# A change to a kernel

A Trainium2 kernel in Tile for eight cores. Each change is traced through the code before it is run; then its result is given, and at the end why.

## The inputs

From the reference program:

~~~python
kernel_name = 'mk_macaron_d2_jaxref_r8_34aa3e'
~~~

The reference program's inputs, by name, type and shape, before any split over the cores:

~~~text
L0_attn_x: bfloat16 [2, 2048, 128]
L0_attn_w_qkv: bfloat16 [128, 384]
L0_attn_b_qkv: bfloat16 [384]
L0_attn_w_o: bfloat16 [128, 128]
L0_attn_b_o: bfloat16 [128]
L0_ffn_Wg: bfloat16 [8, 128, 512]
L0_ffn_Wu: bfloat16 [8, 128, 512]
L0_ffn_Wd: bfloat16 [8, 512, 128]
L1_attn_Wq: bfloat16 [128, 512]
L1_attn_Wkv: bfloat16 [128, 128]
L1_attn_Wo: bfloat16 [512, 128]
L1_attn_norm_w: bfloat16 [128]
L1_attn_norm_b: bfloat16 [128]
L1_attn_out_norm_w: bfloat16 [128]
L1_attn_out_norm_b: bfloat16 [128]
L1_ffn_router_weight: bfloat16 [128, 16]
L1_ffn_gate_up_proj: bfloat16 [16, 128, 128]
L1_ffn_gate_up_proj_bias: bfloat16 [16, 128]
L1_ffn_down_proj: bfloat16 [16, 64, 128]
L1_ffn_down_proj_bias: bfloat16 [16, 128]
~~~

## The kernel

This version passes the check below. Parts that the changes do not touch are left out, as marked.

~~~python
import numpy as np
import ml_dtypes
import concourse.bass as bass
from concourse import mybir
from concourse.libnrt import (
    TRN2_NUM_CORES_PER_NODE,
    PhysicalAddress,
    get_dma_mask_from_physical,
    logical_to_physical_core_id,
)
from concourse.kernels.custom_comms.operand import DstId, remote_transfer
F32 = mybir.dt.float32
BF16 = mybir.dt.bfloat16
F16 = mybir.dt.float16
F32R = mybir.dt.float32r
U32 = mybir.dt.uint32
ACT = mybir.ActivationFunctionType
ALU = mybir.AluOpType
PSUM = bass.MemoryType.PSUM
NODE = TRN2_NUM_CORES_PER_NODE
P = 128
EPS = 1e-5
def input_shard_spec():
    return {"L0_attn_x": ("core_a", None, None)}
def _phys(arm, rank):
    chip_first = arm.logical - arm.logical % 8
    return logical_to_physical_core_id(chip_first + rank, arm.node_id_4 & 1, trn_type="TRN2")
def _split_engines(src, dsts, per):
    taken, out = 0, []
    for d in dsts:
        free = get_dma_mask_from_physical(src, d) & ~taken
        mine = [e for e in range(16) if free >> e & 1][:per]
        assert len(mine) == per
        m = sum(1 << e for e in mine)
        taken |= m
        out.append(m)
    return out
def kernel(tc, ins, outs):
    nc = tc.nc
    out = outs[0]
    x_in = ins["L0_attn_x"]
    T = 4
    HALF = [slice(0, 256), slice(256, 512)]
    LNEXP = "natural_log_exp_and_others"
    CLAMP = float(7 * 1.702 / (1 + np.exp(-7 * 1.702)))
    SAFE_LO, SAFE_HI = float(2.0 ** -60), float(2.0 ** 60)
    ENG = mybir.EngineType
    from contextlib import ExitStack
    es = ExitStack()
    with es:
        es.enter_context(tc.manual_schedule(engines={ENG.PE, ENG.Activation}))
        const = es.enter_context(tc.tile_pool(name="const", bufs=1))
        act = es.enter_context(tc.tile_pool(name="act", bufs=1))
        small = es.enter_context(tc.tile_pool(name="small", bufs=2))
        es0 = ExitStack()
        pa0 = es0.enter_context(tc.tile_pool(name="pa0", bufs=1))
        psm = es.enter_context(tc.tile_pool(name="psm", bufs=2, space=PSUM))
        def psum_stage(name, bufs=1):
            return tc.tile_pool(name=name, bufs=bufs, space=PSUM, reuse_waits="tile")
        def bank(pool, name, dt=F32, shape=(P, 512)):
            return pool.tile(list(shape), dt, name=name)
        def stile(pool, dt=F32, shape=(P, 2, 512)):
            return pool.tile(list(shape), dt, name="s")
        def mtile(dt=F32, shape=(P, 512)):
            return psm.tile(list(shape), dt, name="m")
        x_bf = const.tile([P, T, P], BF16, name="x_bf")
        s_idx = nc.sync.partition_id() % 4
        xv = x_in[0].rearrange("(p t s) f -> p t s f", t=4, s=4)
        nc.sync.dma_start(out=x_bf[:], in_=xv[:, :, bass.ds(s_idx, 1), :].rearrange("p t o f -> p t (o f)"))
        def inline(name, arr, eng, dt):
            d = nc.inline_tensor(arr, name=name + "_c")
            t = const.tile(list(arr.shape), dt, name=name)
            eng.dma_start(out=t[:], in_=d[:])
            return t
        identb = inline("identb", np.eye(P).astype(ml_dtypes.bfloat16), nc.scalar, BF16)
        center = inline("center", (np.eye(P) - 1.0 / P).astype(np.float32), nc.scalar, F32)
        def load(name, shape, ap, eng=None, dt=BF16):
            t = const.tile(shape, dt, name=name)
            (eng or nc.sync).dma_start(out=t[:], in_=ap)
            return t
        E0 = 8
        Wg = const.tile([P, E0, 512], F32R, name="Wg")
        Wu = const.tile([P, E0, 512], F32R, name="Wu")
        Wd = const.tile([P, E0, 4, P], F32R, name="Wd")
# ... lines 85 to 88 left out
        rows = const.tile([8, P], BF16, name="rows")
# ... lines 90 to 92 left out
        gub = load("gub", [8, 2 * P], ins["L1_ffn_gate_up_proj_bias"].rearrange("(k e) f -> k (e f)", e=2))
        ident = inline("ident", np.eye(P, dtype=np.float16), nc.sync, F16)
        ident32 = inline("ident32", np.eye(P, dtype=np.float32), nc.sync, F32)
        wqkv = load("wqkv", [P, 3 * P], ins["L0_attn_w_qkv"][:])
# ... lines 97 to 110 left out
        eps1 = const.tile([P, 1], F32, name="eps1")
        nc.vector.memset(eps1[:], EPS)
        eps2 = const.tile([P, 1], F32, name="eps2")
        nc.vector.memset(eps2[:], EPS * EPS)
        mean = const.tile([P, P], F32R, name="mean")
        nc.vector.memset(mean[:].bitcast(F32), 1.0 / P)
        wfill = const.tile([P, 256], BF16, name="wfill")
        nc.vector.memset(wfill[:], 0.0)
        hmask = const.tile([P, 2], F32, name="hmask")
# ... lines 120 to 122 left out
        onec = const.tile([P, 1], F32, name="onec")
        nc.vector.memset(onec[:], 1.0)
        oneb = const.tile([1, 1], BF16, name="oneb")
        nc.vector.memset(oneb[:], 1.0)
        bq_pad = const.tile([1, 2, 16, 32], BF16, name="bq_pad")
        nc.vector.memset(bq_pad[:], 0.0)
        nc.vector.tensor_copy(out=bq_pad[:, :, :, 0:8], in_=bqk[:])
        gub_de = const.tile([8, 2, P], BF16, name="gub_de")
        nc.vector.tensor_copy(out=gub_de[:], in_=gub[:].rearrange("k (f c) -> k c f", c=2))
        kv_w = 256 + T * 65
        kv = [const.tile([P, kv_w], F16, name=f"kv{i}") for i in range(4)]
        xr = const.tile([P, 8, T, P], BF16, name="xr")
        x_fin = const.tile([P, T, P], BF16, name="x_fin")
        wqp = pa0.tile([P, 2, 16, 32], F32R, name="wqp")
        wv = const.tile([P, P], F32R, name="wv")
        VP = pa0.tile([P, T, 2, 8 * 136], F32R, name="VP")
        wo_f = const.tile([P, P], F32, name="wo_f")
        wr_f = const.tile([P, 16], F32, name="wr_f")
        iota16 = const.tile([P, 16], F32, name="iota16")
        wq_dup = const.tile([P, 8, 2, 64], F16, name="wq_dup")
        wkv_h = const.tile([P, P], F16, name="wkv_h")
        dnb2 = const.tile([16, P], F16, name="dnb2")
        wo1c = const.tile([P, 4, P], F16, name="wo1c")
        wom = const.tile([P, 4], F32, name="wom")
        qk = pa0.tile([P, 2, 4, 512], F32R, name="qk")
        ok0 = const.tile([P, 1], F32, name="ok0")
        ok1 = const.tile([P, 1], F32, name="ok1")
        bad0 = const.tile([1, 1], mybir.dt.int32, name="bad0")
        bad1 = const.tile([1, 1], mybir.dt.int32, name="bad1")
        Sall = const.tile([P, 8, T], F32, name="Sall")
        xs = [const.tile([P, 512], F32, name=f"x{i}") for i in range(4)]
        xs = xs + xs[0:2]
        gp = nc.gpsimd
        gp.memset(wqp[:].bitcast(F32), 0.0)
# ... lines 157 to 170 left out
        bqk_col = const.tile([P, 8], F32, name="bqk_col")
        gub_col = const.tile([P, 2, 8], F32, name="gub_col")
        col = const.tile([P, 8], F32, name="col")
        BO, NW, NB, OW, OB = range(5)
        def setup_cols():
            pb = mtile(shape=(P, 32))
            for cg in range(8):
                nc.tensor.matmul(pb[:, cg:cg + 1], lhsT=bq_pad[0:1, cg // 4, 4 * (cg % 4):4 * (cg % 4) + 4, :].rearrange("o h d -> o (h d)"),
                                 rhs=oneb[0:1, 0:1], start=(cg == 0), stop=True, skip_group_check=True)
            for c in range(2):
                nc.tensor.matmul(pb[:, 8 + 8 * c:16 + 8 * c], lhsT=gub_de[:, c, :], rhs=identb[0:8, 0:8], start=False, stop=True, skip_group_check=True)
            nc.tensor.matmul(pb[:, 24:29], lhsT=rows[0:5, :], rhs=identb[0:5, 0:5], start=False, stop=True, skip_group_check=True)
            nc.vector.tensor_copy(out=bqk_col[:], in_=pb[:, 0:8])
            nc.vector.tensor_scalar(out=gub_col[:, 0, :], in0=pb[:, 8:16], scalar1=1.702, scalar2=None, op0=ALU.mult)
            nc.vector.tensor_scalar(out=gub_col[:, 1, :], in0=pb[:, 16:24], scalar1=1.0, scalar2=None, op0=ALU.add)
            nc.vector.tensor_copy(out=col[:, 0:5], in_=pb[:, 24:29])
        def setup_wo1():
            nc.vector.tensor_reduce(out=wom[:], in_=wo1[:], axis=mybir.AxisListType.X, op=ALU.add)
            nc.vector.tensor_scalar(out=wom[:], in0=wom[:], scalar1=1.0 / P, scalar2=None, op0=ALU.mult)
            for c in range(4):
                nc.vector.tensor_scalar(out=wo1c[:, c, :], in0=wo1[:, c, :], scalar1=wom[:, c:c + 1], scalar2=None, op0=ALU.subtract)
        def warm(n, w):
            for _ in range(n if w is not None else 0):
                nc.tensor.matmul(w[:, 0:256], lhsT=wfill[:, 0:P], rhs=wfill[:], start=True, stop=True)
        def rstd(ps, d, double=False, w=None):
            sq = act.tile([P, 512], F32R, name="sq")
            lv = act.tile([P, 512], F32, name="lv")
            rs = act.tile([P, 512], F32, name="rs")
            v = [bank(ps, "v0"), bank(ps, "v1")]
            for hh, c in enumerate(HALF):
                nc.scalar.activation(out=sq[:, c], in_=d[hh][:, 0:256], func=ACT.Square)
                warm(3 - 2 * hh, w)
                nc.tensor.matmul(v[hh][:, 0:256], lhsT=mean[:], rhs=sq[:, c], start=True, stop=True)
            warm(12, w)
            for hh, c in enumerate(HALF):
                if double:
                    nc.scalar.activation(out=lv[:, c], in_=v[hh][:, 0:256], func=ACT.Ln, bias=eps2[:], scale=1.0 + EPS)
                else:
                    nc.scalar.activation(out=lv[:, c], in_=v[hh][:, 0:256], func=ACT.Ln, bias=eps1[:])
                nc.scalar.activation(out=rs[:, c], in_=lv[:, c], func=ACT.Exp, scale=-0.5)
            return rs
        def ln(ps, xt, double=False, w=None):
            d = [bank(ps, "d0"), bank(ps, "d1")]
            warm(6, w)
            for hh, c in enumerate(HALF):
                nc.tensor.matmul(d[hh][:, 0:256], lhsT=center[:], rhs=xt[:, c], start=True, stop=True)
            return d, rstd(ps, d, double, w)
        def apply_rs(dst, d, rs):
            for hh, c in enumerate(HALF):
                nc.vector.tensor_tensor(out=dst[:, c], in0=d[hh][:, 0:256], in1=rs[:, c], op=ALU.mult)
        def flag(ok, bad, cnt=None):
            cnt = mtile(shape=(1, 1)) if cnt is None else cnt
            nc.tensor.matmul(cnt[:], lhsT=ok[:], rhs=onec[:], start=True, stop=True)
            nc.vector.tensor_scalar(out=bad[:], in0=cnt[:], scalar1=P - 0.5, scalar2=None, op0=ALU.is_lt)
        def ffn(x_old, x_new, hooks):
            with psum_stage("psl") as ps:
                d, rs = ln(ps, x_old, w=bank(ps, "e0"))
                nc.scalar.preload_act_table(ACT.Silu)
                xn = act.tile([P, 512], F32R, name="xn")
                apply_rs(xn, d, rs)
            with tc.tile_pool(name="sb_ffn", bufs=4) as sb, psum_stage("psf", 3) as ps:
                y = mtile()
                pend = []
                def down(k, h):
                    nc.tensor.matmul(y[:], lhsT=Wd[:, k // 4, k % 4, :], rhs=h[:], start=(k == 0), stop=(k == 31))
                for k in range(32):
                    e, j = k // 4, k % 4
                    g, u = bank(ps, "g"), bank(ps, "u")
                    nc.tensor.matmul(g[:], lhsT=Wg[:, e, j::4], rhs=xn[:], start=True, stop=True)
                    nc.tensor.matmul(u[:], lhsT=Wu[:, e, j::4], rhs=xn[:], start=True, stop=True)
                    sg = sb.tile([P, 512], F32, name="sg")
                    nc.scalar.activation(out=sg[:], in_=g[:], func=ACT.Silu)
                    h = sb.tile([P, 512], F32R, name="h")
                    nc.vector.tensor_tensor(out=h[:], in0=u[:], in1=sg[:], op=ALU.mult)
                    pend.append((k, h))
                    if len(pend) > 2:
                        down(*pend.pop(0))
                    if k in hooks:
                        hooks[k](ps)
                nc.scalar.preload_act_table_set(LNEXP)
                for p in pend:
                    down(*p)
                for c in HALF:
                    nc.vector.scalar_tensor_tensor(out=x_new[:, c], in0=y[:, c], scalar=0.5, in1=x_old[:, c], op0=ALU.mult, op1=ALU.add)
        SC0 = float(8 ** -0.5)
        def rows_of(hf):
            return slice(64 * hf, 64 * hf + 64), slice(64 - 64 * hf, 128 - 64 * hf)
        def attn0_out(aT, x_old, x_new):
            pp = [mtile(), mtile()]
            for hh, c in enumerate(HALF):
                nc.tensor.matmul(pp[hh][:, 0:256], lhsT=wo_f[:], rhs=aT[:, c], start=True, stop=True)
            for hh, c in enumerate(HALF):
                nc.vector.scalar_tensor_tensor(out=x_new[:, c], in0=pp[hh][:, 0:256], scalar=col[:, BO:BO + 1], in1=x_old[:, c], op0=ALU.add, op1=ALU.add)
        def attn0(x_old, x_new):
            with tc.tile_pool(name="sb_a", bufs=1) as sb, tc.tile_pool(name="sb_p", bufs=4) as sbp:
                psl = ExitStack()
                ps = psl.enter_context(psum_stage("psl"))
                e0 = bank(ps, "e0")
                d, rs = ln(ps, x_old, w=e0)
                xn = act.tile([P, 512], F32R, name="xn")
                apply_rs(xn, d, rs)
                def proj(g, pq):
                    for c in range(2):
                        nc.tensor.matmul(pq[c], lhsT=wqp[:, c, 4 * g:4 * g + 4, :].rearrange("p h d -> p (h d)"), rhs=xn[:], start=True, stop=True)
                    nc.vector.tensor_scalar(out=qk[:, 0, g, :], in0=pq[0], scalar1=bqk_col[:, g:g + 1], scalar2=None, op0=ALU.add)
                    if g == 0:
                        nc.scalar.activation(out=qk[:, 1, g, :], in_=pq[1], func=ACT.Identity, bias=bqk_col[:, 4 + g:5 + g])
                    else:
                        nc.vector.tensor_scalar(out=qk[:, 1, g, :], in0=pq[1], scalar1=bqk_col[:, 4 + g:5 + g], scalar2=None, op0=ALU.add)
                def vproj():
                    pv = mtile(shape=(P, T, P))
                    for t in range(T):
                        nc.tensor.matmul(pv[:, t, :], lhsT=xn[:, t * P:(t + 1) * P], rhs=wv[:], start=(t == 0), stop=True, skip_group_check=True)
                    for hf in range(2):
                        nc.vector.tensor_tensor(out=VP[:, :, hf, :].rearrange("p t (h w) -> p t h w", w=136)[:, :, :, 64 * hf:64 * hf + 8],
                                                in0=pv[:, :, 64 * hf:64 * hf + 64].rearrange("p t (h d) -> p t h d", h=8),
                                                in1=bv_bc[:, 64 * hf:64 * hf + 64].rearrange("p (h d) -> p h d", h=8).unsqueeze(1).to_broadcast([P, T, 8, 8]), op=ALU.add)
                aT = sb.tile([P, 512], F32, name="aT")
                R = sb.tile([P, 512], F32, name="R")
                ls = sb.tile([P, 512], F32, name="ls")
                units = [(g, t) for g in range(4) for t in range(T)]
                O = [None, None]
                def scores(g, t):
# ... lines 294 to 302 left out
                    for s in ss:
                        pt = sbp.tile([P, 2, 512], F32R, name="pt")
# ... lines 305 to 307 left out
                def pv_mm(g, t, pts):
                    hf = g // 2
                    if O[hf] is None:
                        O[hf] = mtile()
                    for a in range(2):
                        for jj in range(2):
                            hh = (g % 2) * 4 + 2 * a + jj
                            nc.tensor.matmul(O[hf][:], lhsT=VP[:, t, hf, 128 * hh:128 * hh + 128], rhs=pts[a][:, jj, :],
                                             start=(hh == 0 and t == 0), stop=(hh == 7 and t == 3))
                def norm(hf):
                    vr, sr = rows_of(hf)
                    if hf == 0:
                        nc.vector.reciprocal(out=R[vr, :], in_=O[hf][sr, :])
                        nc.vector.tensor_tensor(out=aT[vr, :], in0=O[hf][vr, :], in1=R[vr, :], op=ALU.mult)
                    else:
                        for c in HALF:
                            nc.scalar.activation(out=ls[vr, c], in_=O[hf][sr, c], func=ACT.Ln)
                            nc.scalar.activation(out=R[vr, c], in_=ls[vr, c], func=ACT.Exp, scale=-1.0)
                        for c in HALF:
                            nc.vector.tensor_tensor(out=aT[vr, c], in0=O[hf][vr, c], in1=R[vr, c], op=ALU.mult)
                proj(0, [e0[:], bank(ps, "e1")[:]])
                psl.close()
                ps = psl.enter_context(psum_stage("pss", 3))
                cur = scores(*units[0])
                vproj()
                for n, (g, t) in enumerate(units):
                    nxt = scores(*units[n + 1]) if n + 1 < len(units) else None
                    pv_mm(g, t, cur)
                    cur = nxt
                    if t == 1 and g < 3:
                        pq = stile(ps)
                        proj(g + 1, [pq[:, 0], pq[:, 1]])
# ... lines 340 to 344 left out
                norm(1)
                attn0_out(aT, x_old, x_new)
                okm = act.tile([P, 512], F32, name="xb")
                nc.gpsimd.tensor_scalar(out=okm[:], in0=R[:], scalar1=SAFE_LO, scalar2=None, op0=ALU.is_ge)
                okn = act.tile([P, 512], F32, name="on")
                nc.gpsimd.tensor_scalar(out=okn[:], in0=R[:], scalar1=SAFE_HI, scalar2=None, op0=ALU.is_le)
                nc.gpsimd.tensor_tensor(out=okm[:], in0=okm[:], in1=okn[:], op=ALU.mult)
                nc.vector.tensor_reduce(out=ok0[:], in_=okm[:], axis=mybir.AxisListType.X, op=ALU.min)
        def attn0_safe(x_old, x_new):
            with tc.tile_pool(name="sb_as", bufs=1) as sb, psum_stage("pss", 3) as ps:
                aT = sb.tile([P, 512], F32, name="aTs")
                nc.vector.memset(aT[:], 0.0)
                with tc.For_i(0, 2) as hf, tc.For_i(0, 2) as g2, tc.For_i(0, T) as t:
                    qs = sb.tile([P, P], F32R, name="qs")
                    nc.vector.tensor_copy(out=qs[:], in_=qk[:, 0, bass.ds(2 * hf + g2, 1), bass.ds(t * P, P)].rearrange("p o n -> p (o n)"))
                    ks = sb.tile([P, 512], F32R, name="ks")
                    nc.vector.tensor_copy(out=ks[:], in_=qk[:, 1, bass.ds(2 * hf + g2, 1), :].rearrange("p o n -> p (o n)"))
                    vs = sb.tile([P, T, 512], F32R, name="vs")
                    nc.vector.tensor_copy(out=vs[:], in_=VP[:, :, bass.ds(hf, 1), bass.ds(512 * g2, 512)].rearrange("p t o n -> p t (o n)"))
                    for j in range(4):
                        s = stile(ps)
                        nc.tensor.matmul(s[:, 0, :], lhsT=qs[32 * j:32 * j + 32, :],
                                         rhs=ks[32 * j:32 * j + 32, :], start=True, stop=True)
                        nm = small.tile([P, 1], F32, name="nm")
                        nc.vector.tensor_reduce(out=nm[:], in_=s[:, 0, :], axis=mybir.AxisListType.X, op=ALU.max)
                        nc.vector.tensor_scalar(out=nm[:], in0=nm[:], scalar1=-SC0, scalar2=None, op0=ALU.mult)
                        p = sb.tile([P, 512], F32, name="ps")
                        nc.scalar.activation(out=p[:], in_=s[:, 0, :], func=ACT.Exp, scale=SC0, bias=nm[:])
                        su = small.tile([P, 1], F32, name="su")
                        nc.vector.tensor_reduce(out=su[:], in_=p[:], axis=mybir.AxisListType.X, op=ALU.add)
                        nc.vector.reciprocal(out=su[:], in_=su[:])
                        nc.vector.tensor_scalar(out=p[:], in0=p[:], scalar1=su[:], scalar2=None, op0=ALU.mult)
                        for kt in range(T):
                            nc.tensor.transpose(s[:, 1, kt * P:(kt + 1) * P], p[:, kt * P:(kt + 1) * P], ident32[:])
                        pT = sb.tile([P, 512], F32R, name="pTs")
                        nc.vector.tensor_copy(out=pT[:], in_=s[:, 1, :])
                        O = mtile(shape=(P, P))
                        for kt in range(T):
                            nc.tensor.matmul(O[:], lhsT=vs[:, kt, P * j:P * j + P],
                                             rhs=pT[:, kt * P:(kt + 1) * P], start=(kt == 0), stop=(kt == 3))
                        nc.vector.scalar_tensor_tensor(out=aT[:, bass.ds(t * P, P)], in0=O[:], scalar=hmask[:, bass.ds(hf, 1)], in1=aT[:, bass.ds(t * P, P)],
                                                       op0=ALU.mult, op1=ALU.add)
                attn0_out(aT, x_old, x_new)
        def ffn_safe(x_old, x_new):
            with psum_stage("psl") as ps:
                d, rs = ln(ps, x_old)
                xn = act.tile([P, 512], F32R, name="xn")
                apply_rs(xn, d, rs)
            with tc.tile_pool(name="sb_ffn", bufs=2) as sb, psum_stage("psf", 3) as ps:
                acc = act.tile([P, 512], F32, name="on")
                nc.vector.memset(acc[:], 0.0)
                with tc.For_i(0, E0) as e:
                    y = mtile()
                    w3 = [sb.tile([P, 512], F32R, name=f"w{i}") for i in range(3)]
                    for i, W in enumerate([Wg[:], Wu[:], Wd[:].rearrange("p e j n -> p e (j n)")]):
                        nc.vector.tensor_copy(out=w3[i][:], in_=W[:, bass.ds(e, 1), :].rearrange("p o n -> p (o n)"))
                    for j in range(4):
                        g, u = bank(ps, "g"), bank(ps, "u")
                        nc.tensor.matmul(g[:], lhsT=w3[0][:, j::4], rhs=xn[:], start=True, stop=True)
                        nc.tensor.matmul(u[:], lhsT=w3[1][:, j::4], rhs=xn[:], start=True, stop=True)
                        sg = sb.tile([P, 512], F32, name="sg")
                        nc.scalar.activation(out=sg[:], in_=g[:], func=ACT.Silu)
                        h = sb.tile([P, 512], F32R, name="h")
                        nc.vector.tensor_tensor(out=h[:], in0=u[:], in1=sg[:], op=ALU.mult)
                        nc.tensor.matmul(y[:], lhsT=w3[2][:, j * P:(j + 1) * P], rhs=h[:], start=(j == 0), stop=(j == 3))
                    nc.vector.tensor_tensor(out=acc[:], in0=y[:], in1=acc[:], op=ALU.add)
                nc.vector.scalar_tensor_tensor(out=x_new[:], in0=acc[:], scalar=0.5, in1=x_old[:], op0=ALU.mult, op1=ALU.add)
        def route_logits(x32):
            lg = mtile(shape=(P, T, 16))
            for t in range(T):
                nc.tensor.matmul(lg[:, t, :], lhsT=x32[:, t * P:(t + 1) * P], rhs=wr_f[:], start=(t == 0), stop=True, skip_group_check=True)
            return lg
        def route(lg):
            mx = small.tile([P, T, 8], F32, name="mx")
            ix = small.tile([P, T, 8], U32, name="ix")
            dd = small.tile([P, T], F32, name="dd")
            th = small.tile([P, T], F32, name="th")
            ixf = small.tile([P, T, 2], F32, name="ixf")
            w = small.tile([P, T, 2], F32, name="w")
            eq = small.tile([P, 2, T, 16], F32, name="eq")
            sc = small.tile([P, T, 16], F16, name="sc")
# ... lines 426 to 441 left out
        def route_t(sc):
            pst = mtile(F16, (16, T, P))
            for t in range(T):
                nc.tensor.transpose(pst[:, t, :], sc[:, t, :], ident[:])
            scT = small.tile([16, T, P], F16, name="scT")
            nc.vector.tensor_copy(out=scT[:], in_=pst[:])
            return scT
        def moe_safe(x_old, x_new):
            with psum_stage("psl") as ps:
                d, rs = ln(ps, x_old)
                xh = act.tile([P, 512], F16, name="xh")
                x32 = act.tile([P, 512], F32, name="x32")
                apply_rs(xh, d, rs)
                apply_rs(x32, d, rs)
                scT = route_t(route(route_logits(x32)))
                y = mtile(shape=(P, T, P))
                for t in range(T):
                    nc.tensor.matmul(y[:, t, :], lhsT=x_old[:, t * P:(t + 1) * P], rhs=ident32[:], start=(t == 0), stop=False, skip_group_check=True)
                    nc.tensor.matmul(y[:, t, :], lhsT=scT[:, t, :], rhs=dnb2[:], start=False, stop=True, skip_group_check=True)
            with tc.tile_pool(name="sb_ms", bufs=1) as sb, psum_stage("psg", 2) as ps:
                acc = sb.tile([P, T, P], F32, name="macc")
                nc.vector.tensor_copy(out=acc[:], in_=y[:])
                guv = gu[:].rearrange("p (k e) f -> p k (e f)", e=2)
                with tc.For_i(0, 8) as k:
                    one = lambda ap: ap.rearrange("p o n -> p (o n)")
                    gb = [bank(ps, "g"), bank(ps, "u")]
                    for c in range(2):
                        nc.tensor.matmul(gb[c][:], lhsT=one(guv[:, bass.ds(k, 1), c::2]), rhs=xh[:], start=True, stop=True)
                    bg = small.tile([P, 2], F32, name="bg")
                    nc.vector.tensor_copy(out=bg[:], in_=one(gub_col[:, :, bass.ds(k, 1)]))
                    sg = sb.tile([P, 512], F16, name="sg_s")
                    nc.scalar.activation(out=sg[:], in_=gb[0][:], func=ACT.Silu, scale=1.702, bias=bg[:, 0:1])
                    ua = sb.tile([P, 512], F16, name="ua_s")
# ... lines 475 to 477 left out
                    nc.vector.tensor_tensor(out=ua[:], in0=ua[:], in1=sg[:], op=ALU.mult)
                    b = bank(ps, "b")
                    nc.tensor.matmul(b[:], lhsT=one(sel[:, bass.ds(k, 1), :]), rhs=scT[:], start=True, stop=True)
                    h = sb.tile([P, 512], F16, name="h_s")
                    nc.vector.tensor_tensor(out=h[:], in0=b[:], in1=ua[:], op=ALU.mult)
                    yk = mtile(shape=(P, T, P))
                    for t in range(T):
                        nc.tensor.matmul(yk[:, t, :], lhsT=h[:, t * P:(t + 1) * P], rhs=one(dn[:, bass.ds(k, 1), :]), start=(t == 0), stop=True, skip_group_check=True)
                    nc.vector.tensor_tensor(out=acc[:], in0=yk[:], in1=acc[:], op=ALU.add)
                nc.vector.tensor_copy(out=x_new[:], in_=acc[:])
        def moe(x_old, x_new, final, hooks):
            with tc.tile_pool(name="sb_m", bufs=3) as sb:
                psl = ExitStack()
                ps = psl.enter_context(psum_stage("psl"))
                d, rs = ln(ps, x_old, w=bank(ps, "e0"))
                nc.scalar.preload_act_table(ACT.Silu)
                xh = act.tile([P, 512], F16, name="xh")
                x32 = act.tile([P, 512], F32, name="x32")
# ... lines 496 to 500 left out
                def gate_up(k):
                    g = [bank(ps, "g"), bank(ps, "u")]
                    gk = gu[:, 2 * k:2 * k + 2, :].rearrange("p e f -> p (e f)")
                    nc.tensor.matmul(g[0][:], lhsT=gk[:, 0::2], rhs=xh[:], start=True, stop=True)
                    nc.tensor.matmul(g[1][:], lhsT=gk[:, 1::2], rhs=xh[:], start=True, stop=True)
                    return g
                def glu(k, g):
                    sg = sb.tile([P, 512], F16, name="sg")
                    nc.scalar.activation(out=sg[:], in_=g[0][:], func=ACT.Silu, scale=1.702, bias=gub_col[:, 0, k:k + 1])
                    ua = sb.tile([P, 512], F16, name="ua")
                    nc.scalar.activation(out=ua[:], in_=g[1][:], func=ACT.Identity, bias=gub_col[:, 1, k:k + 1])
                    ub = sb.tile([P, 512], F16, name="ub")
                    nc.vector.tensor_scalar(out=ub[:], in0=ua[:], scalar1=8.0, scalar2=-6.0, op0=ALU.min, op1=ALU.max)
                    sc_ = sb.tile([P, 512], F16, name="sgc")
                    nc.vector.tensor_scalar(out=sc_[:], in0=sg[:], scalar1=CLAMP, scalar2=None, op0=ALU.min)
                    r1 = sb.tile([P, 512], F16, name="r1")
                    (nc.gpsimd if k % 2 == 0 and k < 6 else nc.vector).tensor_tensor(out=r1[:], in0=ub[:], in1=sc_[:], op=ALU.mult)
                    return r1
                lg = route_logits(x32)
# ... lines 520 to 523 left out
                if final:
                    yy = [mtile(shape=(P, 2, P)), mtile(shape=(P, 2, P))]
                    yt = lambda t: yy[t // 2][:, t % 2, :]
                else:
                    y = mtile()
                if final:
                    for t in range(T):
                        nc.tensor.matmul(yt(t), lhsT=x_old[:, t * P:(t + 1) * P], rhs=ident32[:], start=(t % 2 == 0), stop=False, skip_group_check=True)
                        nc.tensor.matmul(yt(t), lhsT=scT[:, t, :], rhs=dnb2[:], start=False, stop=False, skip_group_check=True)
                else:
                    nc.tensor.matmul(y[:], lhsT=dnb2[:], rhs=scT[:], start=True, stop=False)
                def down(k, h):
                    if final:
                        for t in range(T):
                            nc.tensor.matmul(yt(t), lhsT=h[:, t * P:(t + 1) * P], rhs=dn[:, k, :], start=False, stop=(k == 7), skip_group_check=True)
                    else:
                        nc.tensor.matmul(y[:], lhsT=dn[:, k, :], rhs=h[:], start=False, stop=(k == 7))
                prev = None
                for k in range(8):
                    b = bank(ps, "b")
                    nc.tensor.matmul(b[:], lhsT=sel[:, k, :], rhs=scT[:], start=True, stop=True)
                    if k + 2 < 8:
# ... lines 546 to 548 left out
                    h = sb.tile([P, 512], F16, name="h")
# ... lines 550 to 552 left out
                    prev = (k, h)
                    if k in hooks:
                        hooks[k](ps)
                down(*prev)
                psl.close()
                if not final:
                    nc.scalar.preload_act_table_set(LNEXP)
                    for c_ in range(2):
                        nc.vector.tensor_tensor(out=x_new[:, HALF[c_]], in0=y[:, HALF[c_]], in1=x_old[:, HALF[c_]], op=ALU.add)
                else:
                    nc.scalar.copy(out=x_new[:, 0:2], in_=yy[0][:])
                    nc.vector.tensor_copy(out=x_new[:, 2:4], in_=yy[1][:])
        cc = es.enter_context(tc.collective(replica_groups=[list(range(8))], shared_outs=[kv[1][:], kv[2][:], kv[3][:], xr[:, 1:]], sems=5))
        def kview(i):
            return kv[i][:, 0:256].rearrange("p (a n) -> p a n", a=2)
        def vview(i):
            return kv[i][:, 256:kv_w].rearrange("p (t d) -> p t d", t=T)
        def head_norm(h, O, ao):
            rc = small.tile([P, T, 1], F32, name="rc")
            nc.vector.reciprocal(out=rc[:], in_=O[:, :, 64:65])
            nc.vector.tensor_tensor(out=ao[:, h // 2, :, 64 * (h % 2):64 * (h % 2) + 64], in0=O[:, :, 0:64], in1=rc[:].to_broadcast([P, T, 64]), op=ALU.mult)
        def head_tr(c, ao, aT):
            ptr = mtile(F16, (P, T, P))
            for qt in range(T):
                nc.tensor.transpose(ptr[:, qt, :], ao[:, c, qt, :], ident[:])
            nc.vector.tensor_copy(out=aT[:, c], in_=ptr[:])
        def out_proj(pp, c, aT):
            for hh in range(2):
                nc.tensor.matmul(pp[hh][:, 0:256], lhsT=wo1c[:, c, :], rhs=aT[:, c, 2 * hh:2 * hh + 2], start=(c == 0), stop=(c == 3))
        def attn1_out(ps, pp, x_old, x_new):
            xb = act.tile([P, 512], F32, name="xb")
            nc.gpsimd.tensor_scalar(out=xb[:], in0=x_old[:], scalar1=col[:, OB:OB + 1], scalar2=None, op0=ALU.add)
            rs = rstd(ps, pp)
            on = act.tile([P, 512], F32, name="on")
            for hh, c in enumerate(HALF):
                nc.vector.scalar_tensor_tensor(out=on[:, c], in0=pp[hh][:, 0:256], scalar=col[:, OW:OW + 1], in1=rs[:, c], op0=ALU.mult, op1=ALU.mult)
                nc.vector.tensor_tensor(out=x_new[:, c], in0=on[:, c], in1=xb[:, c], op=ALU.add)
        def attn1(x_old, x_new):
            with tc.tile_pool(name="sb_b", bufs=1) as sb, tc.tile_pool(name="sb_pb", bufs=5) as sbp:
                psl = ExitStack()
                ps = psl.enter_context(psum_stage("psl"))
                e0 = bank(ps, "e0")
                d, rs = ln(ps, x_old, double=True, w=e0)
                xw = act.tile([P, 512], F32, name="x32")
                xT = act.tile([P, T, P], F16, name="xh")
# ... lines 598 to 602 left out
                for r in range(2):
                    nc.tensor.matmul(pk[64 * r:64 * r + 64, 0:256], lhsT=wkv_h[:, 0:64], rhs=xTv[:, :, r, :], start=True, stop=True, skip_group_check=True)
                pvv = mtile(shape=(P, T, 64))
                for t in range(T):
                    nc.tensor.matmul(pvv[:, t, :], lhsT=xT[:, t, :], rhs=wkv_h[:, 64:128], start=(t == 0), stop=True, skip_group_check=True)
                nc.scalar.copy(out=kv[0][:, 0:256], in_=pk[:, 0:256])
                nc.gpsimd.memset(vview(0)[:, :, 64:65], 1.0)
                nc.vector.tensor_copy(out=vview(0)[:, :, 0:64], in_=pvv[:])
                def qproj(hp, pq):
                    for r in range(2):
                        nc.tensor.matmul(pq[r], lhsT=wq_dup[:, 2 * hp + r].rearrange("p r d -> p (r d)"), rhs=xT[:], start=True, stop=True)
                    if hp == 0:
                        nc.scalar.copy(out=qd[:, 0, :], in_=pq[0])
                        nc.vector.tensor_copy(out=qd[:, 1, :], in_=pq[1])
                    else:
                        for r in range(2):
                            nc.vector.tensor_copy(out=qd[:, 2 * hp + r, :], in_=pq[r])
                qproj(0, [e0[:], bank(ps, "e1")[:]])
                psl.close()
                ps = psl.enter_context(psum_stage("pss", 3))
# ... lines 623 to 638 left out
                ao = sb.tile([P, 4, T, P], F16, name="ao")
                aT = sb.tile([P, 4, T, P], F16, name="aT1")
# ... lines 641 to 645 left out
                NU = len(units)
                O = {}
                def scores(h, i, a):
                    s = stile(ps)
                    for r in range(2):
                        nc.tensor.matmul(s[:, r, :], lhsT=kview(i)[64 * r:64 * r + 64, a, :], rhs=qd[64 * r:64 * r + 64, h, :], start=True, stop=True)
                    pt = sbp.tile([P, 2, 512], BF16, name="pt1")
                    nc.scalar.activation(out=pt[:], in_=s[:], func=ACT.Exp, scale=0.125)
                    return pt
                pts = {0: scores(*units[0]), 1: scores(*units[1])}
                later = []
                for n, (h, i, a) in enumerate(units):
                    if n + 2 < NU:
                        pts[n + 2] = scores(*units[n + 2])
                    if h not in O:
                        O[h] = mtile(shape=(P, T, 65))
                    for r in range(2):
                        for qt in range(T):
                            nc.tensor.matmul(O[h][:, qt, :], lhsT=pts[n][:, r, qt * P:(qt + 1) * P], rhs=vview(i)[:, 2 * a + r, :],
                                             start=(i == 0 and a == 0 and r == 0 and qt == 0), stop=(i == 3 and a == 1 and r == 1), skip_group_check=True)
                    del pts[n]
                    if i == 3 and a == 1:
                        nc.vector.tensor_copy(out=Sall[:, h, :], in_=O[h][:, :, 64])
                        head_norm(h, O[h], ao)
                        if h % 2 == 1:
                            later.append((n + 2, h // 2))
                    while later and later[0][0] <= n:
                        head_tr(later.pop(0)[1], ao, aT)
                    if n in (3, 7, 11):
                        pq = stile(ps)
                        qproj((n + 1) // 4, [pq[:, 0], pq[:, 1]])
                psl.close()
                ps = psl.enter_context(psum_stage("psl"))
                pp = [bank(ps, "d0"), bank(ps, "d1")]
                for c in range(3):
                    out_proj(pp, c, aT)
                head_tr(3, ao, aT)
                out_proj(pp, 3, aT)
                attn1_out(ps, pp, x_old, x_new)
                psl.close()
                o1 = small.tile([P, 8 * T], F32, name="o1")
                o2 = small.tile([P, 8 * T], F32, name="o2")
                sv = Sall[:].rearrange("p h t -> p (h t)")
                nc.gpsimd.tensor_scalar(out=o1[:], in0=sv, scalar1=SAFE_LO, scalar2=None, op0=ALU.is_ge)
                nc.gpsimd.tensor_scalar(out=o2[:], in0=sv, scalar1=SAFE_HI, scalar2=None, op0=ALU.is_le)
                nc.gpsimd.tensor_tensor(out=o1[:], in0=o1[:], in1=o2[:], op=ALU.mult)
                nc.vector.tensor_reduce(out=ok1[:], in_=o1[:], axis=mybir.AxisListType.X, op=ALU.min)
        def attn1_safe(x_old, x_new):
            with tc.tile_pool(name="sb_bs", bufs=1) as sb:
                ao = sb.tile([P, 4, T, P], F16, name="ao_s")
                aT = sb.tile([P, 4, T, P], F16, name="aT_s")
                aov = ao[:].rearrange("p c t (u d) -> p c t u d", u=2)
                with psum_stage("pss", 3) as ps, tc.For_i(0, 4) as hc, tc.For_i(0, 2) as hu, tc.For_i(0, T) as qt:
                    ss = []
                    qs = sb.tile([P, P], F16, name="qs1")
                    nc.vector.tensor_copy(out=qs[:], in_=qd[:, bass.ds(2 * hc + hu, 1), bass.ds(qt * P, P)].rearrange("p o n -> p (o n)"))
                    mx = small.tile([P, 2], F32, name="mx1")
                    for hi in range(2):
                        s = stile(ps)
                        for ii in range(2):
                            for kt in range(T):
                                r, a = kt % 2, kt // 2
                                nc.tensor.matmul(s[:, ii, kt * P:(kt + 1) * P], lhsT=qs[64 * r:64 * r + 64, :],
                                                 rhs=kview(2 * hi + ii)[64 * r:64 * r + 64, a, :], start=(kt == 0), stop=True, skip_group_check=True)
                        nc.vector.tensor_reduce(out=mx[:, hi:hi + 1], in_=s[:].rearrange("p i n -> p (i n)"), axis=mybir.AxisListType.X, op=ALU.max)
                        ss.append(s)
                    nm = small.tile([P, 1], F32, name="nm1")
                    nc.vector.tensor_reduce(out=nm[:], in_=mx[:], axis=mybir.AxisListType.X, op=ALU.max)
                    nc.vector.tensor_scalar(out=nm[:], in0=nm[:], scalar1=-0.125, scalar2=None, op0=ALU.mult)
                    p = sb.tile([P, 4, 512], F16, name="p_s")
                    for hi in range(2):
                        nc.scalar.activation(out=p[:, 2 * hi:2 * hi + 2], in_=ss[hi][:], func=ACT.Exp, scale=0.125, bias=nm[:])
                    O = mtile(shape=(P, 65))
                    for i in range(4):
                        ptr = stile(ps, F16, (P, T, P))
                        for kt in range(T):
                            nc.tensor.transpose(ptr[:, kt, :], p[:, i, kt * P:(kt + 1) * P], ident[:])
                        pT = sb.tile([P, T, P], F16, name="pT_s")
                        nc.vector.tensor_copy(out=pT[:], in_=ptr[:])
                        for kt in range(T):
                            nc.tensor.matmul(O[:], lhsT=pT[:, kt, :], rhs=vview(i)[:, kt, :], start=(i == 0 and kt == 0), stop=(i == 3 and kt == 3))
                    rc = small.tile([P, 1], F32, name="rc1")
                    nc.vector.reciprocal(out=rc[:], in_=O[:, 64:65])
                    nc.vector.tensor_scalar(out=aov[:, bass.ds(hc, 1), bass.ds(qt, 1), bass.ds(hu, 1), :].rearrange("p a b c d -> p (a b c d)"),
                                            in0=O[:, 0:64], scalar1=rc[:], scalar2=None, op0=ALU.mult)
                for c in range(4):
                    head_tr(c, ao, aT)
                with psum_stage("psl") as ps:
                    pp = [bank(ps, "d0"), bank(ps, "d1")]
                    for c in range(4):
                        out_proj(pp, c, aT)
                    attn1_out(ps, pp, x_old, x_new)
        nc.scalar.preload_act_table_set(LNEXP)
        with psum_stage("psl") as ps:
            px = [bank(ps, "d0"), bank(ps, "d1")]
            for t in range(T):
                nc.tensor.matmul(px[t // 2][:, (t % 2) * P:(t % 2) * P + P], lhsT=x_bf[:, t, :], rhs=identb[:], start=(t % 2 == 0), stop=True, skip_group_check=True)
            nc.scalar.copy(out=xs[0][:, 0:256], in_=px[0][:, 0:256])
            nc.vector.tensor_copy(out=xs[0][:, 256:512], in_=px[1][:, 0:256])
        ffn(xs[0], xs[1], {20: lambda ps: setup_cols()})
        attn0(xs[1], xs[2])
        bad = {}
        def fetch(key, t):
            bad["v" + key] = nc.values_load(t[0:1, 0:1], min_val=0, max_val=1)
            tc.mark_branch_hint_location("fix" + key, "LikelyTaken")
        ffn(xs[2], xs[3], {12: lambda ps: flag(ok0, bad0, bank(ps, "g", shape=(1, 1))), 24: lambda ps: fetch("0", bad0)})
        with tc.If(bad["v0"] != 0, preferred_fallthrough_block=True, label="fix0", name="fix0"):
            attn0_safe(xs[1], xs[2])
            ffn_safe(xs[2], xs[3])
        es0.close()
        qd = es.enter_context(tc.tile_pool(name="pqd", bufs=1)).tile([P, 8, 512], F16, name="qd")
        moe(xs[3], xs[4], False, {})
        attn1(xs[4], xs[5])
        moe(xs[5], x_fin, True, {1: lambda ps: flag(ok1, bad1, bank(ps, "b", shape=(1, 1))), 5: lambda ps: fetch("1", bad1)})
        with tc.If(bad["v1"] != 0, preferred_fallthrough_block=True, label="fix1", name="fix1"):
            attn1_safe(xs[4], xs[5])
            moe_safe(xs[5], x_fin)
        for arm in tc.SwitchCoreId([ENG.Pool], n=4 * NODE):
            me = arm.logical % 8
            if me != 0:
                dst = _phys(arm, 0)
                m = get_dma_mask_from_physical(arm.pa.phys, dst)
                pa = PhysicalAddress.from_phys(dst)
                cc.remote_dma_fused([remote_transfer(dst_ids=[DstId(rid=pa.rid, pnc=pa.pnc)], dma_engine_mask=m,
                                                     remote_sem=cc.sems[3 + me // 4].sem, src=x_fin[:], dst=xr[:, me])])
            else:
                cc.wait_entry_barrier(synchronizes=[xr[:, 1:]])
                cc.wait_inc(cc.sems[3], 48, acquire=[xr[:, 1:4]])
                cc.wait_inc(cc.sems[4], 32, acquire=[xr[:, 4:8]])
        od = [const.tile([P, T, 4, P], BF16, name=f"od{b}") for b in range(2)]
        for b in range(2):
            for s in range(4):
                r = 4 * b + s
                src = x_fin if r == 0 else xr[:, r]
                (nc.vector.tensor_copy if s % 2 == 0 else nc.scalar.copy)(out=od[b][:, :, s, :], in_=src[:] if r == 0 else src)
            (nc.sync if b == 0 else nc.scalar).dma_start(out=out[b].rearrange("(p t s) f -> p (t s f)", t=4, s=4), in_=od[b][:].rearrange("p t s f -> p (t s f)"))
~~~

## The check

Each version is built for the chip and then run in the instruction-level simulator with its race detector on. The run must end, and the outputs must be finite and agree with the reference within bounds. A version can fail by a data race, a semaphore race, a deadlock, NaN or inf, wrong values, a read of memory that it has not written, or a refusal by the build. The simulator fills memory that was never written with NaN and refuses most reads of bytes that still belong to an earlier tile. Tile gives a tile its slot at its first write; tiles of one tag take their slots in the order in which the code first writes them, while other ready work may be reordered; a deadlock over slots is found when the kernel is built.

## Change 1, to the kernel above

~~~diff
--- before.py
+++ after.py
@@ -43,7 +43,7 @@
     HALF = [slice(0, 256), slice(256, 512)]
     LNEXP = "natural_log_exp_and_others"
     CLAMP = float(7 * 1.702 / (1 + np.exp(-7 * 1.702)))
-    SAFE_LO, SAFE_HI = float(2.0 ** -60), float(2.0 ** 60)
+    SAFE_LO, SAFE_HI = float(2.0 ** 59), float(2.0 ** 60)
     ENG = mybir.EngineType
     from contextlib import ExitStack
     es = ExitStack()
~~~

### Trace

1. One hunk, one line: `SAFE_LO` goes from 2^-60 to 2^59; `SAFE_HI` stays 2^60. No buffer, bank, semaphore, tag, shape or index moves. The printed readers are the `is_ge` on `R` in `attn0` and on `sv` in `attn1`.

2. Flag 0. `R` holds a reciprocal of a softmax sum: `nc.vector.reciprocal(out=R[vr, :], ...)` for hf 0, Exp(-Ln) for hf 1. For scores of ordinary size it is far below 2^59, so `okm` is 0.0, the product with `okn` is 0.0, and the min-reduce gives `ok0` = 0 on each partition. In `flag`, `cnt` = sum of 128 zeros = 0, and 0 < 127.5 writes `bad0` = 1. `values_load(... max_val=1)` admits 1. Core by core, `fix0` is now taken.

3. Flag 1. `Sall` holds sums of exponentials from `O[h][:, :, 64]`; 2^59 is out of ordinary reach. `ok1` = 0, `bad1` = 1, `fix1` taken. Both bodies were already built, with the same slots, so slot cycles and space do not change; what is new is that they run. Do they compute the same thing?

4. Are the inputs of `attn0_safe(xs[1], xs[2])` intact? `xs = xs + xs[0:2]` makes xs[4] the tensor x0 and xs[5] the tensor x1. x1 is rewritten only by `attn1`, later. `qk` and `VP` live in `pa0`, closed by `es0.close()` after fix0. Intact.

5. `attn0_safe` by hand. hf=0, g2=0, t=0: `qs` takes group 0, `vs` takes columns 0..511; j=0 uses rows 0..31 and `vs[:, kt, 0:128]`, window hh=0. Middle, hf=1, g2=0, j=2: group 2, window 256..383, hh=2. Last, hf=1, g2=1, j=3: group 3, window 896..1023 of 1088, hh=7, equal to `hh = (g % 2) * 4 + 2 * a + jj`. Head 7's values sit at 136*7+64 = 1016..1023, inside. Each j takes a fresh `s`, so row tiles do not share a bank while their tiles are live. `aT` starts at zero and adds masked O; the `hmask` fill is left out. Exp takes the maximum off, p is normalised, and O is divided no second time. It matches.

6. `ffn_safe`: e=0..7, j=0..3, `w3[0][:, j::4]` equals `Wg[:, e, j::4]`; `y` groups start at j=0 and stop at j=3; `acc` is zeroed first. PSUM: g and u at 3 buffers is 6 banks, plus 2 for psm, 8 in all.

7. `attn1_safe`: hc=0, hu=0, qt=0 reads `qd[:, 0]`; the last reads head 7. Key tile kt uses r=kt%2, a=kt//2, and value tile kt=2a+r, as in the fast path. `ss` holds two of three `s` slots and `ptr` takes the third; the two Exp reads precede the transposes, so slots free. The `aov` index [hc, qt, hu] equals `ao[:, h // 2, :, 64 * (h % 2)...]`.

8. Do row tiles collide there? kt=0 contracts rows 0..63 and kt=1 rows 64..127, both into `s[:, ii, ...]`, one bank, all four quadrants, consecutive on TensorE. The Trainium skill's PSUM page reports that unordered writes from different row tiles of one tiling mode into one bank × quadrant raise a collision. The fast path gives each r its own bank; this loop does not. On silicon this is a real hazard. Columns are disjoint, so bytes do not overlap, and start only at kt=0 clears the bits, so values in issue order are right. Whether the race detector models row-tile overlap inside TensorE cannot be read from the code. This remains open.

9. `moe_safe(xs[5], x_fin)`: y gathers x_old and the bias term, `acc` copies it, and k=0..7 each add `yk`; three tags at 2 buffers is 6 banks plus 2. The clamp lines for `ua` are left out. `x_fin` is written before the sends that read it.

10. Remote traffic: kv arrival waits belong to `attn1`, outside the If, and no remote write lies in either body; all cores only take longer.

11. Weighing: the edit forces the fallback that recomputes the same layers. Its printed indices agree with the fast path. The riskiest access is the shared bank in step 8; disjoint columns keep its values right. A pass is likelier, with a bank conflict as the main alternative.

Verdict before the run: it passes the check (chance of passing: 66 in 100).

### Result

The version failed with a data race.

~~~text
concourse.bass_interp.WorkerRaceCondition: Worker process crashed during simulation: 1 (exit code 1), 2 (exit code 1), 3 (exit code 1), 4 (exit code 1), 5 (exit code 1), 6 (exit code 1), 7 (exit code 1), 8 (exit code 1)
Worker 1 raised bass_rust.PsumBankConflict: PSUM bank conflict (core 0): PE WRITE(s_3732) and the earlier PE WRITE(s_3732) both use PSUM bank 2, partitions 0-31, and nothing orders them: the earlier instruction is PE instruction #2906 and engine PE is only synchronized with PE instructions through #2904. PSUM collision: two Tensor Engine matmuls from different row tiles (stationary operands at SBUF partitions 0 and 64, tiling mode 64x128) write the same PSUM bank quadrant (partitions 0-127 and 0-127) without ordering. The PE array runs different row tiles of one tiling mode concurrently; on tr [cut]
Prior Instruction I-3733 :  PE Matmult out=[dt.float32@s_3732_set:[[1024, 128], [1, 128]]] in=[dt.float16@kv0_204_set:[[516, 64], [1, 128]], dt.float16@qs1_3729_set:[[128, 64], [1, 128]]] start_tensor_calc=True stop_tensor_calc=True tile_size=(64, 128) tile_position=(0, 0) ldweights=False  layer=timed_kernel
Current Instruction I-3734 :  PE Matmult out=[dt.float32@s_3732_set+128:[[1024, 128], [1, 128]]] in=[dt.float16@kv0_204_set+33024:[[516, 64], [1, 128]], dt.float16@qs1_3729_set+8192:[[128, 64], [1, 128]]] start_tensor_calc=False stop_tensor_calc=True tile_size=(64, 128) tile_position=(64, 0) ldweights=False  layer=timed_kernel
Prior Instruction Traceback:
File "kernel.py", line 761, in kernel
attn1_safe(xs[4], xs[5])
File "kernel.py", line 708, in attn1_safe
nc.tensor.matmul(s[:, ii, kt * P:(kt + 1) * P], lhsT=qs[64 * r:64 * r + 64, :],
~~~

## Trying a fix

Step 8 found it. In `attn1_safe`, PE instruction #2906 (I-3734, row tile at partition 64) follows I-3733 (partition 0) into `s_3732`, bank 2, with PE synchronized only through #2904. The repair must give each `r` its own bank and move the probability reads to match.

~~~diff
--- before.py
+++ after.py
@@ -706,6 +706,6 @@
                             for kt in range(T):
                                 r, a = kt % 2, kt // 2
-                                nc.tensor.matmul(s[:, ii, kt * P:(kt + 1) * P], lhsT=qs[64 * r:64 * r + 64, :],
-                                                 rhs=kview(2 * hi + ii)[64 * r:64 * r + 64, a, :], start=(kt == 0), stop=True, skip_group_check=True)
+                                nc.tensor.matmul(s[:, r, (2 * ii + a) * P:(2 * ii + a + 1) * P], lhsT=qs[64 * r:64 * r + 64, :],
+                                                 rhs=kview(2 * hi + ii)[64 * r:64 * r + 64, a, :], start=(ii == 0 and a == 0), stop=True, skip_group_check=True)
                         nc.vector.tensor_reduce(out=mx[:, hi:hi + 1], in_=s[:].rearrange("p i n -> p (i n)"), axis=mybir.AxisListType.X, op=ALU.max)
                         ss.append(s)
@@ -720,5 +720,6 @@
                         ptr = stile(ps, F16, (P, T, P))
                         for kt in range(T):
-                            nc.tensor.transpose(ptr[:, kt, :], p[:, i, kt * P:(kt + 1) * P], ident[:])
+                            cb = 2 * (i % 2) + kt // 2
+                            nc.tensor.transpose(ptr[:, kt, :], p[:, 2 * (i // 2) + kt % 2, cb * P:(cb + 1) * P], ident[:])
                         pT = sb.tile([P, T, P], F16, name="pT_s")
                         nc.vector.tensor_copy(out=pT[:], in_=ptr[:])
~~~

Each bank of `s` now has one row tile, started once by its first matmul and filled by four disjoint 128-column blocks. The maximum and Exp cover both banks as before, and the transposes pick the permuted blocks, so `pT` still pairs with `vview(i)[:, kt, :]`. Slots and sizes are unchanged. The remaining risk is a fault hidden behind this one, in the rest of `attn1_safe` or in `moe_safe`, including its left-out lines; a pass is likelier. Chance of passing: 86 in 100.

The patched version passed the check.

The run confirms that one bank per row tile, with the transposes reading the permuted blocks, cures the fault; the patched version was not run on a chip. `SAFE_LO` keeps its changed value and no ordering is added. The two hunks depend on each other and were tested only together. One attribution in the try is wrong: it says "#2906 (I-3734", but the message gives #2906 to the earlier instruction, I-3733. The try's "must" is also too strict: an order between the two row tiles' writes would also answer the message, but that was not tried.

## Why change 1 failed

Two TensorE writes from different row tiles of one tiling mode need an order between them when they meet in one PSUM bank and quadrant, even at disjoint columns. The rule comes from the message and from the Trainium skill's PSUM page, which measured error 1004 for such writes at four or more fp32 columns per matmul. These write 128, so a chip would be expected to raise that error too. Before the change the same lines stood unreached, provided the safety flags came out good.

The trace in hindsight. Step 8 found the exact pair, then left it at "This remains open". Step 11 set a pass above the bank conflict with "disjoint columns keep its values right". That weighing let issue order on one engine and disjoint bytes excuse a shared bank. Neither does: the page cited in step 8 leaves the ordering of different row tiles to software. The check also lists a data race as a failure in itself, so right values could not earn a pass. The printed `lhsT=qs[64 * r:64 * r + 64, :]` beside `s[:, ii, ...]`, with nothing between kt=0 and kt=1, decided it.

Step 5's "Each j takes a fresh `s`, so row tiles do not share a bank" holds for the scores of `attn0_safe` while their tiles are live; step 8 put the same question to `attn1_safe` and found a shared bank. Step 3 rightly found that `fix1` now runs, as the traceback shows; step 2's same reasoning for `fix0` follows from the code, though the message does not show that branch. Step 4's "x1 is rewritten only by `attn1`" overlooks `attn1_safe(xs[4], xs[5])`, which writes x1 too; that write also comes after fix0, so nothing turns on it.

To carry over. When an edit makes a fallback branch run for the first time, check its matmuls whose stationary operands start at different SBUF partitions: unordered writes from two row tiles of one tiling mode into one PSUM bank quadrant can collide even at disjoint columns.
